# A change to a kernel

A Trainium2 kernel in Tile for eight cores. Each change is traced through the code before it is run; then its result is given, and at the end why.

## The inputs

From the reference program:

~~~python
kernel_name = 'mk_conv_seq_d1_conv_nhwc256_f00ea6'
~~~

The reference program's inputs, by name, type and shape, before any split over the cores:

~~~text
x: bfloat16 [16, 64, 64, 256]
L0_conv_qkv_w: bfloat16 [256, 768]
L0_conv_qkv_b: bfloat16 [768]
L0_conv_proj_w: bfloat16 [256, 256]
L0_conv_proj_b: bfloat16 [256]
L0_conv_n1_w: bfloat16 [256]
L0_conv_n1_b: bfloat16 [256]
L0_conv_n2_w: bfloat16 [256]
L0_conv_n2_b: bfloat16 [256]
L0_conv_mlp_w1: bfloat16 [256, 512]
L0_conv_mlp_b1: bfloat16 [512]
L0_conv_mlp_w2: bfloat16 [512, 256]
L0_conv_mlp_b2: bfloat16 [256]
~~~

## The kernel

This version passes the check below.

~~~python
import numpy as np
import concourse.bass as bass
import concourse.tile as tile
from concourse import mybir
from concourse.libnrt import ArmIdentity
from concourse.kernels.custom_comms.operand import get_peer_info
BF = mybir.dt.bfloat16
F32 = mybir.dt.float32
U16 = mybir.dt.uint16
ACT = mybir.ActivationFunctionType
ALU = mybir.AluOpType
POOL = mybir.EngineType.Pool
SP = mybir.EngineType.SP
NARM = 512
Q0 = [0, 9, 18, 27, 36, 45, 54]
QN = [9, 9, 9, 9, 9, 9, 10]
K0 = [0, 8, 17, 26, 35, 44, 53]
GROUPS = [[0, 1, 2, 3], [4, 5, 6]]
STYPE = [0, 1, 1, 1, 1, 1, 2]
SCALE = 32 ** -0.5
BIG = -30000.0
def input_shard_spec():
    return {"x": (("core_a", "core_b", "hbm"), None, None, None)}
def _rel(s, i):
    return min(max(i - 1, 0), 61) - K0[s]
def _mask_tables():
    left = np.zeros((128, 128), np.float32)
    for r in range(9):
        for a in range(11):
            for b in range(11):
                if not (r <= a <= r + 2):
                    left[r, a * 11 + b] = BIG
                if not (r <= b <= r + 2):
                    left[9 + r, a * 11 + b] = BIG
    offs = {}
    cols = []
    o = 0
    for ty, s in ((0, 0), (1, 1), (2, 6)):
        for gi, g in enumerate(GROUPS):
            offs[(ty, gi)] = o
            for blk in g:
                for i in range(Q0[s], Q0[s] + QN[s]):
                    for j in range(Q0[blk], Q0[blk] + QN[blk]):
                        v = np.zeros(32, np.float32)
                        v[_rel(s, i)] = 1.0
                        v[9 + _rel(blk, j)] = 1.0
                        cols.append(v)
                        o += 1
    right = np.stack(cols, axis=1)
    l4 = np.zeros((128, 128), np.float32)
    r4 = np.zeros((128, o), np.float32)
    for g in range(4):
        l4[32 * g:32 * g + 32] = left[:32]
        r4[32 * g:32 * g + 32] = right
    return l4, r4, offs, o
def kernel(tc, ins, outs):
    nc = tc.nc
    I = {k.replace("L0_conv_", ""): v for k, v in ins.items()}
    x2d = I["x"].rearrange("b h w c -> (b h w) c")
    out2d = outs[0].rearrange("b h w c -> (b h w) c")
    l4, r4, moffs, mtot = _mask_tables()
    l4_d = nc.inline_tensor(l4, name="mask_left")
    r4_d = nc.inline_tensor(r4, name="mask_right")
    eye_d = nc.inline_tensor(np.eye(128, dtype=np.float32), name="eye128")
    log2pa = {}
    for k in range(NARM):
        a = ArmIdentity(k, n=NARM)
        log2pa[(a.node_id_4, a.logical)] = a.pa
    from contextlib import ExitStack
    es = ExitStack()
    with es:
        sb = lambda name, bufs: es.enter_context(tc.sbuf_pool(name=name, bufs=bufs))
        es.enter_context(tc.manual_schedule(engines={mybir.EngineType.Activation, mybir.EngineType.PE}))
        cp = sb("const", 1)
        xp = sb("xp", 16)
        hp = sb("hp", 3)
        h2p = sb("h2p", 4)
        qkp = sb("qkp", 2)
        wp_ = sb("wp_", 2)
        vp = sb("vp", 2)
        pp = sb("pp", 2)
        rp = sb("rp", 2)
        tp = sb("tp", 2)
        gp = sb("gp", 4)
        op = sb("op", 2)
        sp = sb("sp", 2)
        psS = es.enter_context(tc.psum_pool(name="psS", bufs=1))
        psO = es.enter_context(tc.psum_pool(name="psO", bufs=1))
        psW = es.enter_context(tc.psum_pool(name="psW", bufs=2))
        S = psS.tile([128, 4, 512], F32, name="S", tag="S")
        xT = [[xp.tile([128, 2, 512], BF, name=f"xT{i}_{j}", tag="xT") for j in range(8)] for i in range(2)]
        def load(img):
            for j in range(8):
                nc.sync.dma_start_transpose(xT[img][j][:], x2d[img * 4096 + j * 512: img * 4096 + (j + 1) * 512, :])
        def const(shape, dt, name):
            return cp.tile(shape, dt, name=name)
        wqkv_raw = gp.tile([128, 2, 768], BF, name="wqkv_raw", tag="G")
        w1_raw = gp.tile([128, 2, 512], BF, name="w1_raw", tag="G")
        wqkv = const([128, 2, 768], BF, "wqkv")
        wp = const([128, 2, 256], BF, "wp")
        w1 = const([128, 2, 512], BF, "w1")
        w2 = const([128, 4, 256], BF, "w2")
        vecs = const([128, 18], BF, "vecs")
        vecf = const([128, 18], F32, "vecf")
        b1c = const([128, 4], BF, "b1c")
        b2b = const([128, 2, 256], BF, "b2b")
        ident = const([128, 128], BF, "ident")
        ml = const([128, 128], BF, "ml")
        mr = const([128, mtot], BF, "mr")
        ones = const([128, 32], BF, "ones")
        qkb = const([128, 2], F32, "qkb")
        pbe = const([128, 2], F32, "pbe")
        b1e = const([128, 4], F32, "b1e")
        vbb = const([128, 2], BF, "vbb")
        SET = "natural_log_exp_and_others"
        def load(img, js):
            for j in js:
                nc.sync.dma_start_transpose(xT[img][j][:], x2d[img * 4096 + j * 512: img * 4096 + (j + 1) * 512, :])
        load(0, range(2))
        nc.scalar.preload_act_table_set(SET)
        with nc.allow_non_contiguous_dma("small vectors"):
            vec = lambda nm, c, n: nc.gpsimd.dma_start(vecs[:, c:c + n], I[nm].rearrange("(m p) -> p m", p=128))
            nc.sync.dma_start(wqkv_raw[:], I["qkv_w"].rearrange("(k p) m -> p k m", p=128))
            vec("n1_w", 0, 2)
            vec("n1_b", 2, 2)
            vec("qkv_b", 8, 6)
            load(0, range(2, 4))
            nc.gpsimd.dma_start(ml[:], l4_d[:])
            nc.gpsimd.dma_start(mr[:], r4_d[:])
            load(0, range(4, 8))
            vec("n2_w", 4, 2)
            vec("n2_b", 6, 2)
            vec("proj_b", 14, 2)
            nc.gpsimd.dma_start(ident[:], eye_d[:])
            nc.sync.dma_start(wp[:], I["proj_w"].rearrange("(k p) m -> p k m", p=128))
            nc.sync.dma_start(w1_raw[:], I["mlp_w1"].rearrange("(k p) m -> p k m", p=128))
            nc.sync.dma_start(w2[:], I["mlp_w2"].rearrange("(k p) m -> p k m", p=128))
            nc.sync.dma_start(b1c[:], I["mlp_b1"].rearrange("(m p) -> p m", p=128))
            for t in range(2):
                nc.sync.dma_start(b2b[:, t, :], I["mlp_b2"][:].partition_broadcast(128))
        load(1, range(8))
        nc.vector.memset(ones[:], 1.0)
        def fold0():
            nc.vector.tensor_copy(vecf[:, 0:4], vecs[:, 0:4])
            nc.vector.tensor_copy(vecf[:, 8:14], vecs[:, 8:14])
            for k in range(2):
                nc.vector.tensor_scalar(wqkv[:, k, :], wqkv_raw[:, k, :], vecf[:, k:k + 1], None, op0=ALU.mult)
        def fold_bias(dst, w, m, src, add):
            pb = psW.tile([128, 512], F32, name="pw", tag="w")
            for k in range(2):
                nc.tensor.matmul(pb[:, 0:1], w[:, k, m * 128:(m + 1) * 128], src[k], start=(k == 0), stop=(k == 1))
            nc.vector.tensor_tensor(dst, pb[:, 0:1], add, op=ALU.add)
        def fold1():
            n1b = [vecs[:, 2 + k:3 + k] for k in range(2)]
            for m in range(2):
                fold_bias(qkb[:, m:m + 1], wqkv_raw, m, n1b, vecf[:, 8 + m:9 + m])
            for m in range(2):
                fold_bias(vbb[:, m:m + 1], wqkv_raw, 4 + m, n1b, vecf[:, 12 + m:13 + m])
        def fold2():
            nc.vector.tensor_copy(vecf[:, 4:8], vecs[:, 4:8])
            nc.vector.tensor_copy(vecf[:, 14:16], vecs[:, 14:16])
            for k in range(2):
                nc.vector.tensor_scalar(w1[:, k, :], w1_raw[:, k, :], vecf[:, 4 + k:5 + k], None, op0=ALU.mult)
            for m in range(2):
                fold_bias(pbe[:, m:m + 1], wp, m, [vbb[:, k:k + 1] for k in range(2)], vecf[:, 14 + m:15 + m])
            for m in range(4):
                fold_bias(b1e[:, m:m + 1], w1_raw, m, [vecs[:, 6 + k:7 + k] for k in range(2)], b1c[:, m:m + 1])
        class Asinh:
            def __init__(self, dst, src, before=None, eng=None):
                self.dst, self.src, self.before = dst, src, before
                self.eng = eng or nc.gpsimd
            def prep(self):
                if self.before:
                    self.before()
                self.u = tp.tile([128, 2, 512], F32, name="u", tag="u")
                self.eng.tensor_tensor(self.u[:], self.src[:], self.src[:], op=ALU.mult)
            def p1(self):
                u, x = self.u, self.src
                nc.scalar.activation(u[:], u[:], ACT.Ln, bias=1.0)
                nc.scalar.activation(u[:], u[:], ACT.Exp, scale=0.5)
                sg = tp.tile([128, 2, 512], BF, name="sg", tag="sg")
                nc.vector.tensor_scalar(sg[:].bitcast(U16), x[:].bitcast(U16), 0x7FFF, None, op0=ALU.bitwise_and)
                nc.vector.tensor_tensor(u[:], sg[:], u[:], op=ALU.add)
            def p2(self):
                u, x = self.u, self.src
                sg = tp.tile([128, 2, 512], BF, name="sg", tag="sg")
                d = self.dst
                L = tp.tile([128, 2, 512], BF, name="L", tag="L")
                nc.scalar.activation(L[:], u[:], ACT.Ln)
                nc.vector.tensor_scalar(sg[:].bitcast(U16), x[:].bitcast(U16), 0x8000, 0x3F80, op0=ALU.bitwise_and, op1=ALU.bitwise_or)
                v = lambda t: t[:].rearrange("p k (r c) -> p k r c", c=64)
                self.eng.tensor_tensor(d, v(L), v(sg), op=ALU.mult)
        big = lambda nm: hp.tile([128, 64, 2, 64], BF, name=nm, tag="h")
        h1 = [None, None]
        A = [None, None]
        H2 = {}
        G = {}
        def a1(img, j, eng=None):
            return Asinh(h1[img][:, 8 * j:8 * j + 8].rearrange("p r k c -> p k r c"), xT[img][j], eng=eng)
        def proj(img, j):
            for m in range(2):
                ps = psW.tile([128, 512], F32, name="pw", tag="w")
                for hh in range(2):
                    nc.tensor.matmul(ps[:].rearrange("p (r c) -> p r c", c=64), wp[:, hh, m * 128:(m + 1) * 128],
                                     A[img][:, 8 * j:8 * j + 8, hh, :], start=(hh == 0), stop=(hh == 1))
                xt = xT[img][j]
                nc.vector.scalar_tensor_tensor(xt[:, m, :], ps[:], pbe[:, m:m + 1], xt[:, m, :], op0=ALU.add, op1=ALU.add)
        def a2(img, j):
            H2[img, j] = h = h2p.tile([128, 2, 512], BF, name=f"h2_{img}_{j}", tag="h2")
            return Asinh(h[:].rearrange("p k (r c) -> p k r c", c=64), xT[img][j], before=lambda: proj(img, j))
        def qkv(img, s):
            hv = h1[img]
            Kt = qkp.tile([128, 2, 7, 121], BF, name="Kt", tag="K")
            Qt = qkp.tile([128, 2, 640], BF, name="Qt", tag="Q")
            Vt = vp.tile([128, 7, 256], BF, name="Vt", tag="V")
            Wt = wp_.tile([128, 2, 7, 121], BF, name="Wt", tag="W")
            work = []
            def window(b):
                nc.gpsimd.tensor_copy(Wt[:, :, b, :].rearrange("p k (r c) -> p k r c", c=11),
                                      hv[:, K0[s]:K0[s] + 11, :, K0[b]:K0[b] + 11].rearrange("p r k c -> p k r c"))
            def kproj(hh, b0, nb):
                ps = psW.tile([128, 512], F32, name="pw", tag="w")
                for k in range(2):
                    nc.tensor.matmul(ps[:, :nb * 121], wqkv[:, k, (2 + hh) * 128:(3 + hh) * 128],
                                     Wt[:, k, b0:b0 + nb, :].rearrange("p b t -> p (b t)"), start=(k == 0), stop=(k == 1))
                nc.vector.tensor_copy(Kt[:, hh, b0:b0 + nb, :].rearrange("p b t -> p (b t)"), ps[:, :nb * 121])
            def qproj(hh, r0, nr):
                ps = psW.tile([128, 512], F32, name="pw", tag="w")
                for k in range(2):
                    nc.tensor.matmul(ps[:, :nr * 64].rearrange("p (r c) -> p r c", c=64), wqkv[:, k, hh * 128:(hh + 1) * 128],
                                     hv[:, Q0[s] + r0:Q0[s] + r0 + nr, k, :], start=(k == 0), stop=(k == 1))
                nc.vector.tensor_scalar(Qt[:, hh, r0 * 64:(r0 + nr) * 64], ps[:, :nr * 64], qkb[:, hh:hh + 1], None, op0=ALU.add)
            def vproj(b0, nb):
                ps = psW.tile([128, 512], F32, name="pw", tag="w")
                for b in range(nb):
                    for k in range(2):
                        nc.tensor.matmul(ps[:121, b * 256:(b + 1) * 256], Wt[:, k, b0 + b, :], wqkv[:, k, 512:768], start=(k == 0), stop=(k == 1))
                nc.vector.tensor_copy(Vt[:121, b0:b0 + nb, :], ps[:121, :nb * 256].rearrange("p (b c) -> p b c", b=nb))
            def w4():
                for b in range(7):
                    window(b)
            n2 = QN[s] - 5
            work = [w4,
                    lambda: (qproj(0, 0, 5), qproj(0, 5, n2)),
                    lambda: (qproj(1, 0, 5), qproj(1, 5, n2)),
                    lambda: (kproj(0, 0, 4), kproj(0, 4, 3)),
                    lambda: (vproj(0, 2), vproj(2, 2)),
                    lambda: (vproj(4, 2), vproj(6, 1)),
                    lambda: (kproj(1, 0, 4), kproj(1, 4, 3))]
            return (Qt, Kt, Vt), work
        class HG:
            def __init__(self, img, s, gi, hh, QKV):
                self.img, self.s, self.gi, self.hh = img, s, gi, hh
                self.Qt, self.Kt, self.Vt = QKV
                self.grp = GROUPS[gi]
                self.nr = QN[s]
                self.offs = {}
                o = 0
                for b in self.grp:
                    self.offs[b] = o
                    o += self.nr * QN[b]
                self.n = o
            def scores(self):
                n, nr, hh, offs = self.n, self.nr, self.hh, self.offs
                mo = moffs[(STYPE[self.s], self.gi)]
                Qv = self.Qt[:].rearrange("p h (r c) -> p h r c", c=64)
                for g in range(4):
                    nc.tensor.matmul(S[:121, g, :n], ml[32 * g:32 * g + 18, :121], mr[32 * g:32 * g + 18, mo:mo + n],
                                     start=True, stop=False, tile_position=(32 * g, 0))
                for b in self.grp:
                    w = QN[b]
                    for g in range(4):
                        nc.tensor.matmul(S[:121, g, offs[b]:offs[b] + nr * w],
                                         self.Kt[32 * g:32 * g + 32, hh, b, :],
                                         Qv[32 * g:32 * g + 32, hh, 0:nr, Q0[b]:Q0[b] + w],
                                         start=False, stop=(b == self.grp[-1]), tile_position=(32 * g, 0))
            def exp(self):
                n = self.n
                self.P = P = pp.tile([128, 4, 360], BF, name="P", tag="P")
                nc.scalar.activation(P[:121, :, :n], S[:121, :, :n], ACT.Exp, scale=SCALE)
            def pv(self):
                n, nr, hh, offs, P = self.n, self.nr, self.hh, self.offs, self.P
                self.O = O = psO.tile([128, 512], F32, name="O", tag="O")
                self.D = D = psO.tile([128, 512], F32, name="D", tag="D")
                for g in range(4):
                    nc.tensor.matmul(D[32 * g:32 * g + 32, :n], ones[:121, :32], P[:121, g, :n],
                                     start=True, stop=True, tile_position=(0, 32 * g))
                for b in self.grp:
                    w = QN[b]
                    for g in range(4):
                        nc.tensor.matmul(O[32 * g:32 * g + 32, offs[b]:offs[b] + nr * w],
                                         self.Vt[:121, b, hh * 128 + 32 * g:hh * 128 + 32 * g + 32],
                                         P[:121, g, offs[b]:offs[b] + nr * w],
                                         start=True, stop=True, tile_position=(0, 32 * g))
            def norm(self):
                n, nr, hh, s, O = self.n, self.nr, self.hh, self.s, self.O
                r = rp.tile([128, 360], F32, name="r", tag="r")
                nc.scalar.activation(r[:, :n], self.D[:, :n], ACT.Ln)
                nc.scalar.activation(r[:, :n], r[:, :n], ACT.Exp, scale=-1.0)
                rows = A[self.img][:, Q0[s]:Q0[s] + nr, hh]
                runs = [(0, 4)] if self.gi == 0 else [(4, 2), (6, 1)]
                for b0, nb in runs:
                    w, lo = QN[b0], self.offs[b0]
                    hi = lo + nb * nr * w
                    src = lambda t: t[:, lo:hi].rearrange("p (b r c) -> p b r c", b=nb, c=w)
                    nc.vector.tensor_tensor(rows[:, :, Q0[b0]:Q0[b0] + nb * w].rearrange("p r (b c) -> p b r c", c=w),
                                            src(O), src(r), op=ALU.mult)
        def mlp1(img, j):
            g = gp.tile([128, 4, 512], BF, name="G", tag="G")
            h2 = H2[img, j]
            for m in range(4):
                for k in range(2):
                    nc.tensor.matmul(S[:, m, :], w1[:, k, m * 128:(m + 1) * 128], h2[:, k, :], start=(k == 0), stop=(k == 1))
                nc.scalar.activation(g[:, m, :], S[:, m, :], ACT.Gelu, bias=b1e[:, m:m + 1])
            G[img, j] = g
        def gelu_batch(img, js):
            nc.scalar.preload_act_table_set("gelu_and_others")
            for j in js:
                mlp1(img, j)
            nc.scalar.preload_act_table_set(SET)
        def mlp2(img, j, i):
            g, xt = G[img, j], xT[img][j]
            ps = psW.tile([128, 512], F32, name="pw", tag="w")
            for t in range(2):
                for k in range(4):
                    nc.tensor.matmul(ps[:, t * 256:(t + 1) * 256], g[:, k, i * 256 + t:i * 256 + 256:2], w2[:, k, :], start=(k == 0), stop=False)
                for c in range(2):
                    nc.tensor.matmul(ps[:, t * 256 + c * 128:t * 256 + (c + 1) * 128],
                                     xt[:, c, i * 256 + t:i * 256 + 256:2], ident[:], start=False, stop=(c == 1))
            ot = op.tile([128, 512], BF, name="ot", tag="ot")
            nc.vector.tensor_tensor(ot[:], ps[:], b2b[:].rearrange("p t c -> p (t c)"), op=ALU.add)
            send(img, j * 512 + i * 256, ot)
        def send(img, tok, ot):
            st = sp.tile([128, 7, 512], BF, name="st", tag="st")
            dst = lambda q: out2d[(q * 2 + img) * 4096 + tok:(q * 2 + img) * 4096 + tok + 256, :].rearrange("(p t) c -> p (t c)", t=2)
            with tc.collective(replica_groups=[list(range(8))], shared_outs=[st[:]], sems=1, alternate_barrier_sems=True) as cc:
                sem = cc.sems[0]
                for arm in tc.SwitchCoreId([POOL, SP], n=NARM):
                    r = arm.logical % 8
                    base = arm.logical - r
                    root = log2pa[(arm.node_id_4, base)]
                    if r != 0:
                        pi = get_peer_info(arm.pa, root)
                        cc.remote_dma(st[:, r - 1, :], ot[:], remote_sem=sem, pid=pi.peer_pid,
                                      routing_id=pi.peer_routing_id, dma_engine_mask=pi.peer_dma_mask)
                    else:
                        tot = sum(bin(get_peer_info(log2pa[(arm.node_id_4, base + q)], arm.pa).peer_dma_mask).count("1") for q in range(1, 8))
                        cc.wait_entry_barrier(synchronizes=[st[:]])
                        cc.wait_inc(sem, tot, acquire=[st[:]])
                        nc.sync.dma_start(dst(0), ot[:])
                        for q in range(1, 8):
                            nc.sync.dma_start(dst(q), st[:, q - 1, :])
        class Fill:
            def __init__(self, units):
                self.todo = [*units]
                self.half = False
                self.ready = False
            def step(self):
                if not self.todo:
                    return
                unit = self.todo[0]
                if not self.half:
                    if not self.ready:
                        unit.prep()
                    unit.p1()
                    self.half = True
                    self.ready = False
                    if len(self.todo) > 1:
                        self.todo[1].prep()
                        self.ready = True
                else:
                    unit.p2()
                    self.half = False
                    self.todo.pop(0)
            def add(self, units):
                first = not self.todo
                self.todo += units
                if self.todo and not self.ready and not (self.half and len(self.todo) < 2):
                    self.todo[1 if self.half else 0].prep()
                    self.ready = True
            def drain(self, n=99):
                while self.todo and n:
                    self.step()
                    n -= 1
        fill = Fill([])
        h1[0] = big("h1_0")
        fill.add([a1(0, 0, nc.vector), a1(0, 1, nc.vector)])
        fill.drain(1)
        fold0()
        fold1()
        fill.drain()
        nxt, work = qkv(0, 0)
        for w in work:
            w()
        fill.add([a1(0, 2, nc.vector)])
        fill.drain()
        A[0] = big("A0")
        h1[1] = big("h1_1")
        units = {g: [] for g in range(14)}
        for c in range(3, 16):
            units[c - 3 if c < 9 else c - 4].append((a1, c // 8, c % 8))
        for c in range(6):
            units[1 + c].append((a2, 0, c))
            units[8 + c].append((a2, 1, c))
        units[7] += [(a2, 0, 6), (a2, 0, 7)]
        gelu_after = {4: (0, range(0, 4)), 7: (0, range(4, 8)), 11: (1, range(0, 4)), 13: (1, range(4, 6))}
        prev = None
        cur = [HG(0, 0, gi, hh, nxt) for hh in range(2) for gi in range(2)]
        cur[0].scores()
        pcs = []
        for g in range(14):
            img, s = divmod(g, 7)
            if g == 1:
                fold2()
            if g == 7:
                A[1] = big("A1")
            if g + 1 < 14:
                nxt, work = qkv(*divmod(g + 1, 7))
                work[0]()
                wq = work[1:]
                after = [HG(*divmod(g + 1, 7), gi, hh, nxt) for hh in range(2) for gi in range(2)]
            else:
                wq, after = [], []
            mine = units[g]
            steps = 2 * len(mine)
            quota = -(-len(pcs) // (min([b for b in gelu_after if b >= g]) - g + 1))
            first = 0 if quota > 3 else 1
            for i in range(4):
                hg = cur[i]
                hg.exp()
                if i < 3:
                    cur[i + 1].scores()
                elif after and g not in gelu_after:
                    after[0].scores()
                if prev:
                    prev.norm()
                if i == 0:
                    fill.add([f(a, b) for f, a, b in mine])
                if wq:
                    wq.pop(0)()
                hg.pv()
                prev = hg
                if wq and i < 2:
                    wq.pop(0)()
                if i >= first and pcs and quota > 0:
                    mlp2(*pcs.pop(0))
                    quota -= 1
                fill.drain((steps * (i + 1)) // 4 - (steps * i) // 4)
            cur = after
            if g in gelu_after:
                if g == 13:
                    prev.norm()
                    fill.add([a2(1, 6)])
                im, js = gelu_after[g]
                gelu_batch(im, js)
                pcs += [(im, j, i) for j in js for i in range(2)]
                if after:
                    after[0].scores()
        fill.add([a2(1, 7)])
        while pcs:
            mlp2(*pcs.pop(0))
        fill.drain()
        gelu_batch(1, range(6, 8))
        for j in (6, 7):
            for i in range(2):
                mlp2(1, j, i)
~~~

## The check

Each version is built for the chip and then run in the instruction-level simulator with its race detector on. The run must end, and the outputs must be finite and agree with the reference within bounds. A version can fail by a data race, a semaphore race, a deadlock, NaN or inf, wrong values, a read of memory that it has not written, or a refusal by the build. The simulator fills memory that was never written with NaN and refuses most reads of bytes that still belong to an earlier tile. Tile gives a tile its slot at its first write; tiles of one tag take their slots in the order in which the code first writes them, while other ready work may be reordered; a deadlock over slots is found when the kernel is built.

## Change 1, to the kernel above

~~~diff
--- before.py
+++ after.py
@@ -81,6 +81,7 @@
         pp = sb("pp", 2)
         rp = sb("rp", 2)
         tp = sb("tp", 2)
+        up = sb("up", 3)
         gp = sb("gp", 4)
         op = sb("op", 2)
         sp = sb("sp", 2)
@@ -172,7 +173,7 @@
             def prep(self):
                 if self.before:
                     self.before()
-                self.u = tp.tile([128, 2, 512], F32, name="u", tag="u")
+                self.u = up.tile([128, 2, 512], F32, name="u", tag="u")
                 self.eng.tensor_tensor(self.u[:], self.src[:], self.src[:], op=ALU.mult)
             def p1(self):
                 u, x = self.u, self.src
@@ -309,15 +310,22 @@
             g = gp.tile([128, 4, 512], BF, name="G", tag="G")
             h2 = H2[img, j]
             for m in range(4):
+                if m == 1:
+                    ps = psO.tile([128, 512], F32, name="O", tag="O")
+                elif m == 3:
+                    ps = psO.tile([128, 512], F32, name="D", tag="D")
+                else:
+                    ps = psW.tile([128, 512], F32, name="pw", tag="w")
                 for k in range(2):
-                    nc.tensor.matmul(S[:, m, :], w1[:, k, m * 128:(m + 1) * 128], h2[:, k, :], start=(k == 0), stop=(k == 1))
-                nc.scalar.activation(g[:, m, :], S[:, m, :], ACT.Gelu, bias=b1e[:, m:m + 1])
+                    nc.tensor.matmul(ps[:], w1[:, k, m * 128:(m + 1) * 128], h2[:, k, :], start=(k == 0), stop=(k == 1))
+                nc.scalar.activation(g[:, m, :], ps[:], ACT.Gelu, bias=b1e[:, m:m + 1])
             G[img, j] = g
         def gelu_batch(img, js):
             nc.scalar.preload_act_table_set("gelu_and_others")
             for j in js:
                 mlp1(img, j)
-            nc.scalar.preload_act_table_set(SET)
+            if max(js) < 7 or img == 0:
+                nc.scalar.preload_act_table_set(SET)
         def mlp2(img, j, i):
             g, xt = G[img, j], xT[img][j]
             ps = psW.tile([128, 512], F32, name="pw", tag="w")
@@ -351,59 +359,65 @@
                         for q in range(1, 8):
                             nc.sync.dma_start(dst(q), st[:, q - 1, :])
         class Fill:
-            def __init__(self, units):
-                self.todo = [*units]
-                self.half = False
-                self.ready = False
+            def __init__(self):
+                self.todo, self.pend, self.prepped, self.g = [], None, 0, -1
+            def add(self, g, make):
+                self.todo.append((g, make))
+            def prep_next(self):
+                if self.prepped == 0 and self.todo and self.todo[0][0] <= self.g:
+                    self.todo[0] = (self.todo[0][0], self.todo[0][1]())
+                    self.todo[0][1].prep()
+                    self.prepped = 1
             def step(self):
-                if not self.todo:
-                    return
-                unit = self.todo[0]
-                if not self.half:
-                    if not self.ready:
-                        unit.prep()
-                    unit.p1()
-                    self.half = True
-                    self.ready = False
-                    if len(self.todo) > 1:
-                        self.todo[1].prep()
-                        self.ready = True
-                else:
-                    unit.p2()
-                    self.half = False
-                    self.todo.pop(0)
-            def add(self, units):
-                first = not self.todo
-                self.todo += units
-                if self.todo and not self.ready and not (self.half and len(self.todo) < 2):
-                    self.todo[1 if self.half else 0].prep()
-                    self.ready = True
-            def drain(self, n=99):
-                while self.todo and n:
-                    self.step()
-                    n -= 1
-        fill = Fill([])
+                self.prep_next()
+                unit = self.todo.pop(0)[1]
+                self.prepped = 0
+                unit.p1()
+                self.prep_next()
+                old, self.pend = self.pend, unit
+                return old.p2 if old else lambda: None
+            def flush(self):
+                if self.pend:
+                    self.pend.p2()
+                self.pend = None
+            def run(self, n):
+                for _ in range(n):
+                    self.step()()
+        fill = Fill()
         h1[0] = big("h1_0")
-        fill.add([a1(0, 0, nc.vector), a1(0, 1, nc.vector)])
-        fill.drain(1)
+        for j in range(3):
+            fill.add(-1, lambda j=j: a1(0, j, nc.vector))
+        fill.run(1)
         fold0()
         fold1()
-        fill.drain()
+        fill.run(1)
+        fill.flush()
         nxt, work = qkv(0, 0)
         for w in work:
             w()
-        fill.add([a1(0, 2, nc.vector)])
-        fill.drain()
+        fill.run(1)
+        fill.flush()
         A[0] = big("A0")
         h1[1] = big("h1_1")
-        units = {g: [] for g in range(14)}
-        for c in range(3, 16):
-            units[c - 3 if c < 9 else c - 4].append((a1, c // 8, c % 8))
-        for c in range(6):
-            units[1 + c].append((a2, 0, c))
-            units[8 + c].append((a2, 1, c))
-        units[7] += [(a2, 0, 6), (a2, 0, 7)]
-        gelu_after = {4: (0, range(0, 4)), 7: (0, range(4, 8)), 11: (1, range(0, 4)), 13: (1, range(4, 6))}
+        count = {g: 0 for g in range(16)}
+        def unit(g, early, f, img, j):
+            fill.add(early, lambda: f(img, j))
+            count[g] += 1
+        for g in range(14):
+            if g < 6:
+                unit(g, g - 1, a1, (g + 3) // 8, (g + 3) % 8)
+            if 5 <= g < 12:
+                unit(g, g - 1, a1, 1, g - 4)
+            if 1 <= g < 7:
+                unit(g, g, a2, 0, g - 1)
+            if g == 7:
+                unit(g, g, a2, 0, 6)
+                unit(g, g, a2, 0, 7)
+            if g >= 8:
+                unit(g, g, a2, 1, g - 8)
+        unit(14, 14, a2, 1, 6)
+        unit(15, 14, a2, 1, 7)
+        gelu_after = {4: (0, range(0, 4)), 8: (0, range(4, 8)), 11: (1, range(0, 4))}
         prev = None
         cur = [HG(0, 0, gi, hh, nxt) for hh in range(2) for gi in range(2)]
         cur[0].scores()
@@ -421,10 +435,14 @@
                 after = [HG(*divmod(g + 1, 7), gi, hh, nxt) for hh in range(2) for gi in range(2)]
             else:
                 wq, after = [], []
-            mine = units[g]
-            steps = 2 * len(mine)
-            quota = -(-len(pcs) // (min([b for b in gelu_after if b >= g]) - g + 1))
+            slots = [[], [], [], []]
+            n = count[g]
+            for i in range(n):
+                slots[4 * i // n].append(0)
+                slots[(4 * i + 2) // n if n < 3 else (4 * i + 2) // n].append(1)
+            quota = -(-len(pcs) // (min([b for b in gelu_after if b >= g], default=13) - g + 1))
             first = 0 if quota > 3 else 1
+            p2 = None
             for i in range(4):
                 hg = cur[i]
                 hg.exp()
@@ -435,31 +453,44 @@
                 if prev:
                     prev.norm()
                 if i == 0:
-                    fill.add([f(a, b) for f, a, b in mine])
+                    fill.g = g
+                    fill.prep_next()
                 if wq:
                     wq.pop(0)()
                 hg.pv()
                 prev = hg
                 if wq and i < 2:
                     wq.pop(0)()
+                for kind in slots[i]:
+                    if kind == 0:
+                        p2 = fill.step()
+                    else:
+                        p2()
                 if i >= first and pcs and quota > 0:
                     mlp2(*pcs.pop(0))
                     quota -= 1
-                fill.drain((steps * (i + 1)) // 4 - (steps * i) // 4)
+            if g == 0:
+                fill.flush()
             cur = after
             if g in gelu_after:
-                if g == 13:
-                    prev.norm()
-                    fill.add([a2(1, 6)])
+                prev.norm()
+                prev = None
+                fill.flush()
                 im, js = gelu_after[g]
                 gelu_batch(im, js)
                 pcs += [(im, j, i) for j in js for i in range(2)]
-                if after:
-                    after[0].scores()
-        fill.add([a2(1, 7)])
+                after[0].scores()
+        prev.norm()
+        fill.g = 14
         while pcs:
             mlp2(*pcs.pop(0))
-        fill.drain()
+        fill.run(1)
+        gelu_batch(1, range(4, 6))
+        fill.run(1)
+        fill.flush()
+        for j in (4, 5):
+            for i in range(2):
+                mlp2(1, j, i)
         gelu_batch(1, range(6, 8))
         for j in (6, 7):
             for i in range(2):
~~~

### Trace

1. Hunks in order.
 - New pool `up`, 3 buffers.
 - `u` (128x2x512 F32, 4096 B per partition) moves there from `tp` (2 buffers).
 - `mlp1` leaves `S` and uses tags w, O, w, D for m = 0..3. `gelu_batch` skips the closing `SET` load for image 1 with max(js) = 7.
 - `Fill` is rewritten: `step` runs `p1` of one unit, preps the next, and hands back `p2` of the previous one (`pend`).
 - The start uses three a1 units. The unit table becomes a FIFO of (earliest g, make).
 - `gelu_after` goes from 4, 7, 11, 13 to 4, 8, 11. The quota gets `default=13`. Steps and p2 calls are placed by `slots`.
 - At a batch, `prev.norm()`, `prev = None` and `flush()` come first. The tail is rewritten.

2. Space. Growth is 3 x 4096 - 2 x 4096 = 4096 B. The big pools are: xp 32768, hp 49152, h2p 8192, qkp 11904, wp_ 6784, vp 7168, pp 5760, rp 2880, tp 8192, up 12288, gp 16384, op 2048, sp 14336. Constants are about 13.7 KB (`mr` is 1792 columns, 3584 B). The sum is near 191500 B against about 208 KiB (212992 B), so it fits. PSUM is S 4 banks + O 1 + D 1 + w 2 = 8, as before.

3. Do three `u` slots suffice? During a step the live ones are the old `pend`, the unit just given `p1`, and the unit prepped after it: three. A fourth is written only in the next `step`. With n = 2, `slots` is [step],[p2],[step],[p2]; with n = 3 it is [step,p2],[step],[p2,step],[p2]; with n = 1, step at 0 and p2 at 2. Every returned p2 is called before the next step, so the old `u` is read first.

4. Is h1 written before qkv reads it, now that p2 lags a unit? Start: run(1) gives p1(0). The second run gives p1(1) and p2(0), and the flush gives p2(1). Rows 0..15 exist, and qkv(0,0) reads 0..10. The third run and its flush write rows 16..23. At g=0 qkv(0,1) reads 8..18. The unit a1(0,3) is flushed by `if g == 0: fill.flush()`, and qkv(0,2) at g=1 reads up to 27. This is covered.

5. Middle trips. At g=1 the steps are a1(0,4), a2(0,0); the second returns p2 of a1(0,4), so rows to 39 exist when g=2 reads 26..36. At g=3 a1(0,6) is finished, and g=4 reads 44..54. At g=4 a1(0,7) is finished, and g=5 reads 53..63. At g=5 the order is a1(1,0), a1(1,1), a2(0,4): the third step returns p2 of a1(1,1), called in slot 3, so qkv(1,0) at g=6 has rows 0..15. From g=6 on, each a1 is followed by an a2 in its trip, so its p2 runs there; a1(1,7) at g=11 is followed by a2(1,3), and qkv(1,6) at g=12 has row 63.

6. Can `step` pop an unprepped entry? `prep_next` needs `todo[0][0] <= self.g`. Heads in trip g carry g-1 or g, and `fill.g = g` is set at i = 0. The number of steps equals `count[g]`, so the FIFO stays aligned. The two last units carry 14 and wait for `fill.g = 14`. `unit` binds f, img, j as arguments, so no late binding occurs.

7. Does `proj` read A too early? a2(0,c) has earliest g = c+1. `fill.g` moves only after `prev.norm()` at i = 0, or after the batch's norm. By then rows to 9c+8 are normalised; it reads 8c..8c+7. a2(0,6) and a2(0,7) in g=7 follow all seven groups. In the tail, `prev.norm()` precedes a2(1,6) and a2(1,7). `pbe` comes from `fold2` at g=1, before the first a2. Each a1 finished with xT at least one whole trip before the a2 that rewrites it. A1 takes the slot of h1_0, last read in g=5.

8. PSUM reuse in `mlp1`. Tags O and D have one buffer; the last group's O and D are read by `norm`. Would O be awaited by PE while its reader sits behind a gelu in Activation's manual order? `prev.norm()` is emitted before `gelu_batch`, so Ln and Exp on D come first and the DVE multiply needs nothing later. Between mlp1 calls, the matmul into O waits only for the gelu before it. `after[0].scores()` no longer overlaps S with mlp1. The next `pv` writes O and D after those gelus. Tile orders each of these by tile dependencies. Each gelu reads a full 512 columns that two matmuls wrote, with `start` on the first; the Trainium skill's page on PSUM says that a first matmul with its flag clears the bank's bits, so values left by `pv` do not add in.

9. Table sets. Norm and flush use Ln and Exp before the gelu load. After batches 4, 8, 11 and (1,4..5) `SET` returns; (0,4..7) satisfies `img == 0`. After the last batch only PE, DVE and sends remain.

10. The h2 pool has 4 slots. Before the batch at 4: (0,0)..(0,3), the last by flush. Before the batch at 8: p2 has run for (0,4), (0,5), (0,6), (0,7), and flush also runs p2 of a2(1,0), a fifth tile. Does this lock? Its first write is the Pool `tensor_tensor`, which must wait for h2_0_4, freed by `mlp1(0,4)`'s matmuls, emitted after it.

11. Following that wait. PE in its manual order reaches mlp1(0,4) needing h2_0_4 (written), `w1`, a w slot, O after norm, and later D. None comes from the waiting Pool instruction. Activation has only the flush's Ln into `L` before the gelus; L has two slots, and the other holder, a1(1,4), writes h1 and does not wait on h2. G(0,4) needs mlp2(0,0), already issued. The ot slots depend on sends that precede the Pool write. Even a Pool queue blocked in order would be released by those matmuls. So it is a delay, with no cycle.

12. Later h2 counts: (1,0)..(1,3) at 11; then (1,4) to (1,7), with p2 of (1,5) run before the (1,4..5) batch and (1,6), (1,7) before the last. Never more than four.

13. mlp2 quotas and G slots. After 4: 8 pieces, 2 each in 5..8. After 8: 3, 3, 2 in 9..11. After 11: 4 and 4, with `first = 0`. Each list is empty before the next batch, so four G slots suffice; the tail reuses those of (1,0)..(1,3). All 32 pieces are sent, on every core in the same order.

14. Weighing. No early read, missing write or cycle appeared. The riskiest new access is the fifth h2 tile flushed before the batch at g=8. It closes because `nc.tensor.matmul(ps[:], w1..., h2[:, k, :]...)` of mlp1(0,4) needs nothing from that write. The forecast is a pass, with slot deadlock as the leftover risk.

Verdict before the run: it passes the check (chance of passing: 82 in 100).

### Result

The version passed the check.

## Why change 1 passed

A near version deadlocked:

~~~text
concourse.bass_interp.DeadlockException: Deadlock detected!
Tile O_1730 (needed by I-1731, InstMatmult from kernel.py::320) is waiting for a slot of tag 'O' (without tag= or offset=, a tile's tag is its name) of pool 'psO' (bufs=1); all of that tag's slots are held by O_1696.
Tile sg_3137 (needed by I-3140, InstTensorScalarPtr from kernel.py::191) is waiting for a slot of tag 'sg' (without tag= or offset=, a tile's tag is its name) of pool 'tp' (bufs=2); all of that tag's slots are held by sg_1888, sg_1959.
If the tiles on a line above must be live at the same time, raise bufs= for their tag or give some of them another tag.
[cut]
~~~

From that version to this one:

~~~diff
--- before.py
+++ after.py
@@ -470,6 +470,10 @@
                     mlp2(*pcs.pop(0))
                     quota -= 1
+            if g == 0:
+                fill.flush()
             cur = after
             if g in gelu_after:
+                prev.norm()
+                prev = None
                 fill.flush()
                 im, js = gelu_after[g]
~~~

The fragile place is the new `psO.tile([128, 512], F32, name="O", tag="O")` in `mlp1`. `psO` has `bufs=1`, and the last `pv()` before a batch leaves its O unread until `norm`. The printed `prev.norm()` before `fill.flush()` and `gelu_batch` keeps it right: norm's Ln and Exp on Activation come ahead of the gelus, so the DVE multiply can read O and free the slot. `prev = None` stops a second norm.

The near version lacked that call. Its message says `O_1730`, needed by matmul `I-1731`, waits while `O_1696` holds the only slot. Line 320 is the matmul in `mlp1`, and an O written by an earlier `mlp1` call is freed by its own gelu, so `O_1696` is the O of the last `pv()` before the batch. Without the added call its norm is emitted after the gelus; Activation and PE are in `manual_schedule`, so the gelu waits for the matmul, the matmul for the slot, the slot for norm's multiply, and the multiply for an Ln behind the gelu. The `sg_3137` line is likely a consequence: the held `sg_1888` and `sg_1959` are numbered after the stuck matmul. The rule, one slot per `bufs=1` tag, comes from the message and code.

The added `if g == 0` flush matters separately: `qkv(0, 2)` at g=1 reads rows 17..27, and a1(0,3) writes 24..31. Its absence alone: not run.

On a chip. No chip run of this version is shown, and a pass in the simulator leaves that open.

The trace in hindsight. The forecast was right. Step 8 decided it: it asked whether O's reader could sit behind a gelu, and closed that with `prev.norm()`, the very line the near version lacks. Step 4 rightly closed the other added line with the g=0 flush.

Step 11 is false in "Activation has only the flush's Ln into `L` before the gelus": `prev.norm()` also puts an Ln and an Exp there, and a table preload follows; its conclusion stands. Step 14 ranked the fifth h2 tile as riskiest, where the near run shows tag O was the place that broke.

The pass settles the slot doubts of steps 3, 10 and 12 for the build and simulator. No step rested on left-out lines.

To carry over. When a change gives new work a `bufs=1` PSUM tag that earlier work still holds, check that the earlier tile's last reader, and the manually ordered instructions it depends on, are emitted before the new work.
